# A change to a kernel

A Trainium2 kernel in raw Bass. Each change is traced through the code before it is run; then its result is given, and at the end why.

## The inputs

From the reference program:

~~~python
kernel_name = 'mk_audio_tower_d2_tok_audfeat768_r4_2b9d48'
~~~

The reference program's inputs, by name, type and shape:

~~~text
x: float32 [64, 256, 192]
L0_tok_w: float32 [192, 192]
L0_attn_time_decay: float32 [192]
L0_attn_time_first: float32 [192]
L0_attn_time_mix_k: float32 [1, 1, 192]
L0_attn_time_mix_v: float32 [1, 1, 192]
L0_attn_time_mix_r: float32 [1, 1, 192]
L0_attn_Wk: float32 [192, 192]
L0_attn_Wv: float32 [192, 192]
L0_attn_Wr: float32 [192, 192]
L0_attn_Wo: float32 [192, 192]
L0_ffn_in_weight: float32 [768, 192]
L0_ffn_in_bias: float32 [768]
L0_ffn_out_weight: float32 [768, 192]
L1_attn_Wq: float32 [192, 192]
L1_attn_Wk: float32 [192, 192]
L1_attn_bk: float32 [192]
L1_attn_Wv: float32 [192, 192]
L1_attn_bv: float32 [192]
L1_attn_gq: float32 [192]
L1_attn_gk: float32 [192]
L1_attn_Wo: float32 [192, 192]
L1_attn_bo: float32 [192]
L1_ffn_router_w: float32 [8, 192]
L1_ffn_w1: float32 [8, 192, 768]
L1_ffn_b1: float32 [8, 768]
L1_ffn_w2: float32 [8, 768, 192]
L1_ffn_b2: float32 [8, 192]
~~~

## The kernel

This version passes the check below. Parts that the changes do not touch are left out, as marked.

~~~python
from contextlib import ExitStack
import concourse.bass as bass
from concourse import mybir
ALU = mybir.AluOpType
ACT = mybir.ActivationFunctionType
AX = mybir.AxisListType
F32 = mybir.dt.float32
F32R = mybir.dt.float32r
BF16 = mybir.dt.bfloat16
U32 = mybir.dt.uint32
I32 = mybir.dt.int32
P = 128
# ... lines 13 to 20 left out
    def link(self, ins, alone=None):
        self.n += 1
        ins.then_inc(self.sem, 1)
        self.engine.wait_ge(self.sem, self.base + self.n)
        if alone:
            alone(self.engine)
    def end(self):
        assert self.n == self.per_round, (self.n, self.per_round)
def build_tower(nc, a, out):
    NB, T2, C = a["x"].shape
    T = T2 // 2
    F = a["L0_ffn_upT"].shape[1]
    E = a["L1_ffn_routerT"].shape[1]
    HEADS, HD = 12, C // 12
    KC, CL = 2, C - P
    G = 4
    NG = NB // G
    N = G * T
    SEG, M = G + G // 2, N + N // 2
    SIDES = ((slice(0, G), slice(0, N)), (slice(G, SEG), slice(N, M)))
    FM = F // P
    HJ, HC = 4, HEADS // 4
    ET = 512
    ES = ET // P
    REGION = NB * T + ET
    NF, EH = NB * T * 2 // ET, ET // 2
    NT = NF + E - 1
    MAXT = NB * T // ET
    EARLY = 4
    NFU, NU = NF - EARLY, NT - EARLY
# ... lines 51 to 53 left out
    ROW = INFO + C + CL
    assert T == P and N == 512 and 2 * CL == P and NT > 2 * LB and EARLY == LB
    seen = N * (NG - 1)
    assert 2 * seen >= E * 3 * ET and seen >= (E - 1) * ET
    rows_in = nc.dram_tensor("expert_rows_in", (E * REGION + ET, ROW), F32).ap()
    total = out.rearrange("b p c -> (b p) c")
    b1_columns = nc.dram_tensor("b1_columns", (E * P, FM), F32).ap()
    with ExitStack() as ctx:
        def sb(name, shape, dt=F32):
            return ctx.enter_context(nc.sbuf_tensor(name, shape, dt))
        ps = ctx.enter_context(nc.psum_tensor("ps", [P, 8, 512], F32))
# ... lines 65 to 68 left out
        pad_row = sb("pad_row", [1, E], I32)
# ... lines 70 to 77 left out
        w_k = sg("w_k", [P, KC, C])
        w_k_diag = sg("w_k_diag", [P, P])
        w_v = sg("w_v", [P, KC, C])
        w_v_diag = sg("w_v_diag", [P, P])
        w_r = sg("w_r", [P, KC, C])
        w_r_diag = sg("w_r_diag", [P, P])
# ... lines 84 to 93 left out
        tanh_r = sg("tanh_r", [P, M])
# ... lines 95 to 104 left out
        xr, keep = flat(1), steps(1)
        xk, take = flat(2), flat(2)
        xv, take_v = flat(3), flat(3)
        dT = flat(4)
        tanh_d = buf[5][:, 0:G * C].rearrange("p (t c) -> p t c", c=C)
        k_s = sg("k_s", [P, M])
        v_c = sg("v_c", [P, M])
        hB = sg("hB", [P, G, C])
        hnB = sg("hnB", [P, G, C])
        hTB = sg("hTB", [P, KC, N], F32R)
        hTB_lo = sg("hTB_lo", [P, KC, N], F32R)
        hC = sg("hC", [P, G, C])
        hnC = sg("hnC", [P, G, C])
# ... lines 118 to 127 left out
        hTC = sg("hTC", [P, KC, N])
        before = sg("before", [P, P], BF16)
# ... lines 130 to 133 left out
        region_off = sg("region_off", [P, G, E])
# ... lines 135 to 149 left out
        rstdB = sg("rstdB", [P, G])
        shiftB = sg("shiftB", [P, G])
# ... lines 152 to 154 left out
        rstdC = sg("rstdC", [P, G])
        shiftC = sg("shiftC", [P, G])
# ... lines 157 to 191 left out
        n_seen = sg("n_seen", [P, E])
        begun = sg("begun", [P, 2, NU])
        n_tok = sg("n_tok", [P, E])
        pad_token = sg("pad_token", [P, ES], I32)
        pad_tile = xt[:, :, 0:ROW]
# ... lines 197 to 201 left out
        at = [0, E * MAXT, 2 * E * MAXT, 3 * E * MAXT, 3 * E * MAXT + NU * 2 * E, 3 * E * MAXT + NU * 3 * E]
# ... lines 203 to 248 left out
        names = """tok_in weights_in passed gaps_zeroed ident_ready pool_consts dve_consts
            x_loaded x_diffed dT_psum dT_ready tok_psum tanh_ready
            a_stats a_rstd a_hn a_hT_psum a_hT xr_ready xk_ready xv_ready r_psum k_psum v_psum
            tanh_r_ready k_ready v_ready
            keep_arg keep_ready take_arg take_ready z_ready zexp_ready sy_ready
            oproj_psum h_kept hB_ready
            b_stats b_rstd b_hn b_hT_psum b_hT b_low up_high up_split up_psum hid_ready down_psum hC_ready
            c_stats c_rstd c_hn c_hT_psum c_hT
            res_ready qkv_psum qkv_out qk_stats qk_rstd q_norm k_norm kT_psum kT_ready qT_psum qT_ready
# ... lines 258 to 264 stand in the diff
            d_wkv d_tok d_b d_c d_r d_qk d_v d_route d_init d_table d_exp d_pick d_w2
            p_a p_b p_c p_r p_qk p_count p_tok p_init""".split()
        S = {n: ctx.enter_context(nc.semaphore(n)) for n in names}
# ... lines 268 to 272 left out
        W1_LOADS, BIAS_LOADS = 3, 2
        e_rows_in = [ctx.enter_context(nc.semaphore(f"e_rows_in{b}")) for b in range(LB)]
# ... lines 275 to 280 stand in the diff
            if isinstance(i, int):
                return [i - n if 0 <= i - n < NG else None for n in range(-1, 5)]
            return [i - n for n in range(-1, 5)]
        def rounds(engine, round_):
            for i in range(-1, 5):
                round_(i)
            with engine.Fori(5, NG - 1) as i:
# ... lines 288 to 334 left out
        def compact(bank):
            return ps[:, bank:bank + 2, :].rearrange("p b n -> p (b n)")[:, 2 * N - M:2 * N]
# ... lines 337 to 339 left out
        def _(sp):
            x_view = a["x"].rearrange("b (t two) c -> t b (two c)", two=2)
            sp.dma_start(xt[:, :, :], x_view[:, 0:G, :]).then_inc(S["x_loaded"], 16)
            for dst, src in chunked(w_tok, a["L0_tok_w"]):
                sp.dma_start(dst, src).then_inc(S["tok_in"], 16)
# ... lines 345 to 350 left out
            for dst, src in loads:
                sp.dma_start(dst, src).then_inc(S["weights_in"], 16)
            half = C // 2
# ... lines 354 to 359 left out
            for dst, src in loads[-4:]:
                sp.dma_start(dst, src, allow_slow_non_contiguous=True).then_inc(S["weights_in"], 16)
# ... lines 362 to 371 left out
            for dst, src in later:
                sp.dma_start(dst, src).then_inc(S["weights_in"], 16)
# ... lines 374 to 378 left out
            for dst, src in gaps:
                sp.dma_start(dst, src, allow_slow_non_contiguous=True).then_inc(S["weights_in"], 16)
            sp.dma_start(b1_rows, a["L1_ffn_b1"].rearrange("e (m p) -> (e m) p", p=P)).then_inc(S["b1_in"], 16)
            assert len(loads) + len(later) + len(gaps) == SP_LOADS, (len(loads), len(later), len(gaps))
            def load_x(g):
                sp.wait_ge(S["a_stats"], g)
                sp.dma_start(xt[:, :, :], x_view[:, bass.ds(g * G, G), :]).then_inc(S["x_loaded"], 16)
            total_view = total.rearrange("(b p) c -> p b c", p=T)
            def store_h(g):
                sp.wait_ge(S["hF_ready"], G * (g + 1))
                sp.dma_start(total_view[:, bass.ds(g * G, G), :], resC[:, :, :]).then_inc(S["h_stored"], 16)
# ... lines 390 to 404 left out
            keep_h(NG - 1)
            store_h(NG - 4)
            store_h(NG - 3)
            store_h(NG - 2)
# ... lines 409 to 420 stand in the diff
                    sp.wait_ge(S["e_picked"], j - LB + 1)
                    sp.wait_ge(S["e_xT_psum"], j - LB + 1)
                at = sp.value_load(tile_row[0:1, bass.ds(j, 1)], min_val=0, max_val=E * REGION)
                sp.dma_start(ex[u][:, 0:subtiles(t), :],
                             rows_in[bass.ds(at, rows_of(t)), :].rearrange("(p s) c -> p s c", s=subtiles(t)))\
# ... lines 426 to 428 left out
            def biases_of(t, e):
# ... lines 430 to 432 left out
                sp.dma_start(eb1[u][:, :], b1_columns[bass.ds(e * P, P), :]).then_inc(e_bias[u], 16)
# ... lines 434 to 437 left out
            def load_weights(t):
# ... lines 439 to 443 left out
                sp.dma_start(w1_raw[b][:, 0, :], w1[bass.ds(e * C, CH), :]).then_inc(e_w1[b], 16)
                for half in range(2):
                    sp.dma_start(w1_raw[b][half * CL:(half + 1) * CL, 1, :],
                                 w1[bass.ds(e * C + CH, CL), :]).then_inc(e_w1[b], 16)
# ... lines 448 to 457 left out
            sp.wait_ge(S["first_ready"], 1)
            sp.wait_ge(S["b1_stored"], 16)
            load_weights(early(0))
            sp.wait_ge(S["scattered"], 16 * 2 * G * (NG - 1))
# ... lines 462 to 465 left out
            load_rows(early(3))
# ... lines 467 to 473 stand in the diff
            sp.wait_ge(S["e_added"], added((0, NT - 1), 0))
        @block.tensor
        def _(pe):
# ... lines 477 to 484 left out
            def tokens_out(bank, xT, w):
# ... lines 486 to 488 left out
                def x(n, t, k):
                    at = k * N + (2 * n + t) * T
# ... lines 491 to 504 left out
            def channels_out(bank, w, w_diag, rhs):
                out, half = compact(bank), N // 2
# ... lines 507 to 516 left out
            def tokens_paired(bank, xT, w):
# ... lines 518 to 520 left out
                for n, t in tiles:
                    at = (2 * n + t) * T
                    nc.tensor.matmul(o(n, t), xT[:, at:at + T], w[:, 0, :], start=(t == 0), stop=False)
                for n, t in tiles:
                    at = N + t * T
                    last = nc.tensor.matmul(o(n, t), xT[side(n), at:at + T], w[side(n), 1, :],
                                            start=False, stop=(t == 1))
                return last
            def a_delta(g):
# ... lines 530 to 536 stand in the diff
                pe.wait_ge(S["dT_ready"], g + 1)
                if isinstance(g, int) and g == 0:
                    pe.wait_ge(S["tok_in"], 16 * KC)
                tokens_out(0, dT, w_tok).then_inc(S["tok_psum"], 1)
            def expert_biases():
                pe.wait_ge(S["b1_in"], 16)
                nc.tensor.transpose(ps[0:P, 7, 0:E * FM], b1_rows,
                                    ident[0:E * FM, 0:E * FM]).then_inc(S["b1_psum"], 1)
            def a_hidden(g):
                if isinstance(g, int) and g == 0:
                    expert_biases()
                pe.wait_ge(S["a_hn"], g + 1)
                if not isinstance(g, int) or g > 0:
# ... lines 550 to 570 stand in the diff
                    pe.wait_ge(S["tanh_ready"], ga + 1)
                tokens_paired(0, sy, w_o).then_inc(S["oproj_psum"], 1)
            def b_transposes(g):
                pe.wait_ge(S["b_hn"], g + 1)
                if not isinstance(g, int) or g > 1:
                    pe.wait_ge(S["hF_ready"], G * (g - 1))
                transposes(hnB, 2).then_inc(S["b_hT_psum"], 1)
            def c_transposes(g):
                pe.wait_ge(S["c_hn"], g + 1)
                if not isinstance(g, int) or g > 0:
                    pe.wait_ge(S["exp_ready"], 2 * G * g - 1)
                transposes(hnC, 4).then_inc(S["c_hT_psum"], 1)
# ... lines 583 to 587 left out
            def b_mlp_up(g, m):
                if isinstance(g, int) and g == 0 and m == 0:
                    pe.wait_ge(S["up_split"], 1)
                pe.wait_ge(S["b_low"], g + 1)
                if m >= 2:
                    pe.wait_ge(S["hid_ready"], FM * g + m - 1)
# ... lines 594 to 604 left out
            def b_mlp_down(g, ts):
                pe.wait_ge(S["hid_ready"], FM * g + FM)
                for t in ts:
                    for m in range(FM):
                        last = nc.tensor.matmul(ps[:, 2 + t // 2, (t % 2) * C:(t % 2 + 1) * C],
                                                hid[:, m, t * T:(t + 1) * T], w_down[:, m, :],
                                                start=(m == 0), stop=(m == FM - 1))
                if t == G - 1:
                    last.then_inc(S["down_psum"], 1)
            def c_qkv(g, ts):
                pe.wait_ge(S["c_hT"], g + 1)
                half = C + C // 2
# ... lines 617 to 622 stand in the diff
                        pe.wait_ge(S["qkv_out"], G * g + t - 1)
                    for n in range(2):
                        nc.tensor.matmul(o(t, n), hTC[:, n, t * T:(t + 1) * T], w_qkv[:, n, n, :],
                                         start=True, stop=False)
                    nc.tensor.matmul(o(t, 0)[:, C:half], ones_bf[:, :], b_qkv[:, 0:C // 2], start=False, stop=False)
# ... lines 628 to 639 left out
            def counts(groups):
                pe.wait_ge(S["base_ready"], groups)
                nc.tensor.matmul(ps[:, 7, 0:E], ones_bf[:, :], run_bf[:, :],
                                 start=True, stop=True).then_inc(S["counts_psum"], 1)
            def c_keys(g, gr):
                if gr is not None:
                    pe.wait_ge(S["slots_ready"], gr + 1)
# ... lines 647 to 653 stand in the diff
                if t == 0:
                    pe.wait_ge(S["q_norm"], g + 1)
                    pe.wait_ge(S["kT_ready"], G * g + G)
                else:
                    pe.wait_ge(S["qT_ready"], G * g + t)
                    if gb is not None:
                        pe.wait_ge(S["hC_ready"], gb + 1)
                heads_transposed(7 if t == 0 else 3, qpad, t).then_inc(S["qT_psum"], 1)
            def c_scores(g, t, half):
# ... lines 663 to 666 left out
                else:
                    pe.wait_ge(S["exp_ready"], 2 * (G * g + t - 1) + half + 1)
# ... lines 669 to 674 left out
            def c_values(g, t, gb):
                pe.wait_ge(S["vpad_ready"], G * g + t + 1)
                if t == 0 and gb is not None:
                    pe.wait_ge(S["hC_ready"], gb + 1)
# ... lines 679 to 720 left out
            def e_transposes(t):
                j, u = number(t), t[1]
                pe.wait_ge(e_rows_in[u], (t[0] + 1) * 16)
                if at_least(t, 1):
                    pe.wait_ge(S["x_low"], j)
                    pe.wait_ge(S["e_hid"], FM * (j - 1) + 4)
# ... lines 727 to 731 left out
            def e_up(t):
# ... lines 733 to 736 left out
                if at_least(t, 1):
                    pe.wait_ge(S["e_hid"], FM * j)
                for m in range(FM):
                    if m >= 4:
                        pe.wait_ge(S["e_hid"], FM * j + m - 3)
                    if m == 3 and not at_least(t, 1):
                        pe.wait_ge(S["hF_ready"], G * NG)
# ... lines 744 to 750 left out
            def e_down(t):
                j, b = number(t), t[1] % HB
                pe.wait_ge(S["e_hid"], FM * j + FM)
                pe.wait_ge(S["e_hid_low"], FM * j + FM)
# ... lines 755 to 757 left out
                else:
                    pe.wait_ge(S["counted"], 1)
                for s in range(subtiles(t)):
                    q = slice(s * P, (s + 1) * P)
                    for m in range(FM):
                        nc.tensor.matmul(ps[:, 4 + s, 0:2 * C], h_hi[b][:, m, q], w2_hl[b][:, m, :],
                                         start=(m == 0), stop=False)
# ... lines 765 to 772 stand in the diff
                if gr is not None: c_scores(gr, 3, 0)
                if gr is not None: c_project(gr, 0)
                if gr is not None: c_scores(gr, 3, 1)
                if gr is not None: c_project(gr, 1)
                if last_round(i): e_transposes(early(0))
                if gr is not None: c_values(gr, 2, gc)
                if ga is not None: a_v(ga)
# ... lines 780 to 806 left out
                if gc is not None: c_scores(gc, 0, 1)
                if gb is not None: b_mlp_down(gb, (3,))
                if ga is not None: a_project(ga, gn)
                if gc is not None: c_queries(gc, 1, gb)
                if gc is not None: c_scores(gc, 1, 0)
                if gn is not None: a_hidden(gn)
                if gc is not None: c_scores(gc, 1, 1)
# ... lines 814 to 820 stand in the diff
            pe.wait_ge(S["slots_ready"], NG)
            counts(NG)
# ... lines 823 to 832 left out
        def _(act):
            def two(bank, rows, cols):
                return ps[0:rows, bank:bank + 2, 0:cols]
            def normalise(dst, src, scale, bias, ts):
                for n, t in enumerate(ts):
                    last = nc.scalar.activation(dst(n), src(n), ACT.Identity, bias=bias[:, t:t + 1],
                                                scale=scale[:, t:t + 1])
                return last
            def ln_out(g, name, dst, src, scale, bias):
                act.wait_ge(S[f"{name}_rstd"], g + 1)
                normalise(lambda t: dst[:, t, :], lambda t: src[:, t, :], scale, bias,
                          range(G)).then_inc(S[f"{name}_hn"], 1)
            def a_out(g):
                act.wait_ge(S["a_rstd"], g + 1)
                normalise(lambda t: hnA[:, t * T:(t + 1) * T], lambda t: hA[:, t, 0:P], rstdA, shiftA, range(G))
                normalise(lambda t: hnA[:, N + t % 2 * T + t // 2 * CL:N + t % 2 * T + (t // 2 + 1) * CL],
                          lambda t: hA[:, t, P:C], rstdA, shiftA, range(G)).then_inc(S["a_hn"], 1)
# ... lines 850 to 862 left out
            def c_k_norm(g):
                act.wait_ge(S["qk_rstd"], g + 1)
                normalise(lambda t: kpad[:, t, :, 0:HD], lambda t: heads(qk[:, t, 1, :]), rstd_qk, shift_qk,
                          range(1, 2 * G, 2)).then_inc(S["k_norm"], 1)
# ... lines 867 to 870 left out
            def a_delta(g):
                act.wait_ge(S["dT_psum"], g + 1)
                nc.scalar.activation(dT.rearrange("p (k n) -> p k n", k=KC), two(0, P, N),
                                     ACT.Copy).then_inc(S["dT_ready"], 1)
            def a_scores(g):
                act.wait_ge(S["tok_psum"], g + 1)
                nc.scalar.activation(tanh_d.rearrange("p (h t) c -> p h (t c)", h=2), two(0, P, 2 * C),
                                     ACT.Tanh, scale=0.5).then_inc(S["tanh_ready"], 1)
            def expert_biases():
                act.wait_ge(S["b1_psum"], 1)
                nc.scalar.activation(b1_cols, ps[0:P, 7, 0:E * FM], ACT.Copy).then_inc(S["b1_ready"], 1)
                act.wait_ge(S["b1_ready"], 1)
                act.dma_start(b1_columns.rearrange("(e p) m -> p e m", p=P),
                              b1_cols.rearrange("p (e m) -> p e m", m=FM)).then_inc(S["b1_stored"], 16)
            def a_hidden(g):
                act.wait_ge(S["a_hT_psum"], g + 1)
# ... lines 887 to 901 stand in the diff
            def a_take_exp(g):
                act.wait_ge(S["take_arg"], g + 1)
                nc.scalar.activation(take, take, ACT.Exp).then_inc(S["take_ready"], 1)
            def a_z_exp(g):
                act.wait_ge(S["z_ready"], g + 1)
                nc.scalar.activation(z_s, z_s, ACT.Exp).then_inc(S["zexp_ready"], 1)
            def transposed(g, name, dst, bank):
                act.wait_ge(S[f"{name}_hT_psum"], g + 1)
                nc.scalar.activation(dst[:, :, :], two(bank, P, N), ACT.Copy).then_inc(S[f"{name}_hT"], 1)
            def b_gelu(g, m):
                if isinstance(g, int) and g == 0 and m == 0:
                    act.wait_ge(S["b1_stored"], 16)
                act.wait_ge(S["up_psum"], FM * g + m + 1)
                nc.scalar.activation(hid[:, m, :], ps[:, 2 + m % 2, :], ACT.Gelu,
                                     bias=b_up[:, m:m + 1]).then_inc(S["hid_ready"], 1)
            def c_qkv(g, t):
                act.wait_ge(S["qkv_psum"], G * g + t + 1)
                if not isinstance(g, int) or g > 0:
                    act.wait_ge(S["vpad_ready"], G * (g - 1) + t + 1)
                bank = 4 + 2 * (t % 2)
                nc.scalar.activation(qk[:, t, :, :], two(bank, P, C), ACT.Copy)
                nc.scalar.activation(v_s[:, t, :].rearrange("p (two c) -> p two c", two=2),
                                     ps[:, bank:bank + 2, C:C + C // 2], ACT.Copy).then_inc(S["qkv_out"], 1)
            def c_queries(g, t):
                act.wait_ge(S["qT_psum"], G * g + t + 1)
                nc.scalar.activation(qT[:, t % 2, :], queries_bank(t), ACT.Copy).then_inc(S["qT_ready"], 1)
            def c_exps(g, t, half):
                act.wait_ge(S["max_ready"], 2 * (G * g + t) + half + 1)
# ... lines 930 to 935 left out
            def c_values(g, t):
                act.wait_ge(S["oT_psum"], G * g + t + 1)
                nc.scalar.activation(oT[:, t % 2, 0, :], ps[:, 2, 0:P], ACT.Copy)
                nc.scalar.activation(oT[0:C - P, t % 2, 1, :], ps[0:C - P, 2, P:2 * P],
                                     ACT.Copy).then_inc(S["oT_ready"], 1)
            def r_twice(g):
                act.wait_ge(S["r_hn"], g + 1)
                nc.scalar.activation(hnR_twice, hnR[:, :, CH:C], ACT.Copy).then_inc(S["r_twice"], 1)
            def r_gap(g):
# ... lines 945 to 947 left out
                nc.scalar.activation(rowR[:, :, 0], gap[:, :], ACT.Tanh, scale=-0.5).then_inc(S["egap_ready"], 1)
            def e_weights(t):
                b = t[1] % HB
                act.wait_ge(e_w1[b], uses(t) * 16 * W1_LOADS)
                if at_least(t, HB):
                    act.wait_ge(S["e_up_psum"], FM * (number(t) - HB + 1))
                nc.scalar.activation(w1_hi[b][:, :, :], w1_raw[b][:, :, :], ACT.Copy).then_inc(S["w_high"], 1)
            def e_rows(t):
                b = t[1] % HB
                act.wait_ge(S["e_xT_psum"], number(t) + 1)
                if at_least(t, HB):
                    act.wait_ge(S["e_up_psum"], FM * (number(t) - HB + 1))
                nc.scalar.activation(x_hl[b][:, :, 0:rows_of(t)], ps[:, rows_bank(t):rows_bank(t) + 2, 0:rows_of(t)],
                                     ACT.Copy).then_inc(S["x_high"], 1)
            def e_gelu(t, ms=range(FM)):
                j, u, b, n = number(t), t[1], t[1] % HB, rows_of(t)
                for m in ms:
                    act.wait_ge(S["e_up_psum"], FM * j + m + 1)
# ... lines 966 to 969 left out
                    if at_least(t, 1):
                        act.wait_ge(S["e_hid_low"], FM * (j - 1) + m + 1)
# ... lines 972 to 981 stand in the diff
                if gr is not None: c_residual(gr)
                if gr is not None: c_queries(gr, 0)
                if ga is not None: a_out(ga)
                if gr is not None: c_exps(gr, 0, 0)
                if gr is not None: c_queries(gr, 1)
                if gr is not None: c_exps(gr, 0, 1)
                if ga is not None: a_hidden(ga)
# ... lines 989 to 1039 left out
            for dst, src in loads:
                act.dma_start(dst, src).then_inc(S["weights_in"], 16)
# ... lines 1042 to 1060 left out
        def _(pool):
# ... lines 1062 to 1109 left out
            def r_tokens(g):
# ... lines 1111 to 1114 left out
                if not isinstance(g, int) or g > 0:
# ... lines 1116 to 1118 left out
                tokens.link(nc.gpsimd.tensor_scalar(token_f[:, :], token_f[:, :], float(N), None, ALU.add))
                tokens.end()
# ... lines 1121 to 1128 stand in the diff
                        n = s * G + t
                        nc.gpsimd.indirect_dma_start(
                            rows_in, bass.IndirectOffsetOnAxis(ap=slot_i[:, n:n + 1], axis=0),
                            rowR[:, t, :], None).then_inc(S["scattered"], 16)
            def e_weights(t):
                b = t[1] % HB
                pool.wait_ge(S["w_high"], splits(t))
                if at_least(t, HB):
                    pool.wait_ge(S["e_up_psum"], FM * (number(t) - HB + 1))
# ... lines 1138 to 1150 left out
            def round_(i):
                _, ga, _, gc, gr, gs = stages(i)
# ... lines 1153 to 1168 left out
            pool.wait_ge(S["h_stored"], 16 * NG)
            expert_steps(pool, e_step, 1)
        @block.vector
        def _(dve):
# ... lines 1173 to 1189 left out
            def constants():
# ... lines 1191 to 1217 left out
            tok = Chain(dve, S["d_tok"], 4)
            wkv = Chain(dve, S["d_wkv"], 9)
            lns = {name: Chain(dve, S[f"d_{name}"], 1) for name in "bcr"}
# ... lines 1221 to 1227 stand in the diff
                chain.link(last, stand_alone)
                for t in range(n):
                    last = nc.vector.bn_aggr(mv[:, t, :], st[:, t, :])
                return last
            def a_delta(g):
                dve.wait_ge(S["x_loaded"], 16 * (g + 1))
                nc.vector.tensor_tensor(delta, xt[:, :, 0:C], xt[:, :, C:2 * C],
                                        ALU.subtract).then_inc(S["x_diffed"], 1)
                if isinstance(g, int) and g == 0:
                    zeros()
            def a_tokens(g):
                dve.wait_ge(S["tanh_ready"], g + 1)
                if not isinstance(g, int) or g > 0:
                    dve.wait_ge(S["h_kept"], 16 * g)
                tok.begin(g)
                tok.link(nc.vector.scalar_tensor_tensor(tanh_d, tanh_d, 1.0, delta, ALU.add, ALU.mult))
                tok.link(nc.vector.scalar_tensor_tensor(hA[:, :, :], tanh_d, 0.5, xt[:, :, C:2 * C],
# ... lines 1245 to 1257 stand in the diff
                            chan[:, mix, k:k + 1], hTA[:, segs, 0:T], ALU.mult, ALU.add)
                    last.then_inc(S[name], 1)
            keep_flat = flat(1)
            def a_exponents(g):
                dve.wait_ge(S["k_ready"], g + 1)
# ... lines 1263 to 1268 stand in the diff
                        o_s[:, cols].rearrange("p (g t) -> p g t", t=T)[:, :, 1:T],
                        chan[:, 0, k:k + 1],
# ... lines 1271 to 1273 left out
                nc.vector.tensor_tensor(take, k_s[:, :], o_s[:, 1:M + 1], ALU.subtract).then_inc(S["take_arg"], 1)
            def a_fraction_args(g):
# ... lines 1276 to 1283 left out
            def a_scan_p(g):
                wkv.begin(g, 2)
                dve.wait_ge(S["take_ready"], g + 1)
                dve.wait_ge(S["v_ready"], g + 1)
                wkv.link(nc.vector.tensor_tensor(take_v, take, v_c[:, :], ALU.mult))
                dve.wait_ge(S["keep_ready"], g + 1)
                nc.vector.tensor_tensor_scan(p_s[:, 1:M + 1], keep_flat, take_v, 0.0, ALU.mult, ALU.add)
            def a_scan_q(g):
                wkv.begin(g, 3)
                wkv.link(nc.vector.tensor_tensor_scan(q_s[:, 1:M + 1], keep_flat, take, 0.0, ALU.mult, ALU.add))
            def a_denominator(g):
                wkv.begin(g, 4)
                dve.wait_ge(S["zexp_ready"], g + 1)
                wkv.link(nc.vector.tensor_tensor(keep_flat, z_s, q_s[:, 0:M], ALU.add))
            def a_numerator(g):
                wkv.begin(g, 6)
                wkv.link(nc.vector.tensor_tensor(take_v, z_s, v_c[:, :], ALU.mult))
                wkv.link(nc.vector.tensor_tensor(take_v, take_v, p_s[:, 0:M], ALU.add))
            def a_reciprocal(g, n):
                q = M // 4
                last = nc.vector.reciprocal(keep_flat[:, n * q:(n + 1) * q], keep_flat[:, n * q:(n + 1) * q])
                if n == 3:
                    wkv.begin(g, 5)
                    wkv.link(last)
            def a_gate(g):
                dve.wait_ge(S["tanh_r_ready"], g + 1)
                wkv.begin(g, 8)
                wkv.link(nc.vector.scalar_tensor_tensor(take, tanh_r[:, :], 1.0, take_v, ALU.add, ALU.mult))
                wkv.end()
                nc.vector.tensor_tensor(sy[:, :], take, keep_flat, ALU.mult).then_inc(S["sy_ready"], 1)
            def a_residual(g):
                dve.wait_ge(S["oproj_psum"], g + 1)
                dve.wait_ge(S["h_kept"], 16 * (g + 1))
                nc.vector.scalar_tensor_tensor(
                    hB[:, :, :].rearrange("p (h t) c -> p h (t c)", h=2), ps[:, 0:2, 0:2 * C], 0.5,
                    hA_kept[:, :, :].rearrange("p (h t) c -> p h (t c)", h=2), ALU.mult,
                    ALU.add).then_inc(S["hB_ready"], 1)
# ... lines 1321 to 1325 left out
            def b_mlp_add(g, gc):
# ... lines 1327 to 1334 left out
            def b_stats(g):
                dve.wait_ge(S["hB_ready"], g + 1)
                ln_stats(g, "b", hB, statsB, mvB)
            def c_qk_stats(g):
                dve.wait_ge(S["qkv_out"], G * g + G)
                qkc.begin(g)
                statistics(qkc, lambda n: qk[:, n // 2, n % 2, :], stats_qk, mv_qk, 2 * G).then_inc(S["qk_stats"], 1)
                qkc.end()
            def up_halves():
                dve.wait_ge(S["weights_in"], 16 * N_LOADS)
                nc.vector.tensor_copy(up_hi[:, :, :], up_raw).then_inc(S["up_high"], 1)
                dve.wait_ge(S["up_high"], 1)
                nc.vector.tensor_tensor(up_lo[:, :, :], up_raw, up_hi[:, :, :].bitcast(F32),
                                        ALU.subtract).then_inc(S["up_split"], 1)
            def b_low(g):
                dve.wait_ge(S["b_hT"], g + 1)
                nc.vector.tensor_tensor(hTB_lo[:, :, :], ps[:, 2:4, :], hTB[:, :, :].bitcast(F32),
                                        ALU.subtract).then_inc(S["b_low"], 1)
            def c_keys(g, t):
                dve.wait_ge(S["kT_psum"], G * g + t + 1)
                nc.vector.tensor_tensor(kT[:, t, :].rearrange("p (c k) -> p c k", k=P),
                                        ps[:, 4 + t, 0:HC * P].rearrange("p (c k) -> p c k", k=P),
                                        gamma[:, :].rearrange("p (c o) -> p c o", o=1).to_broadcast([P, HC, P]),
                                        ALU.mult).then_inc(S["kT_ready"], 1)
            def c_max(g, t, half):
                dve.wait_ge(S["scores_psum"], 2 * (G * g + t) + half + 1)
# ... lines 1361 to 1364 left out
            def c_values(g, t):
# ... lines 1366 to 1394 left out
            def pad_fill():
                table.begin(0)
                link = table.link
# ... lines 1398 to 1408 stand in the diff
                link(nc.vector.max_index(most_i[:, :], most_n[:, :], n_seen[:, :]))
# ... lines 1410 to 1412 left out
                nc.vector.tensor_scalar(most_off[:, 0:3], tile_i[0:1, 0:3], float(ET), None, ALU.mult)
# ... lines 1414 to 1423 left out
                nc.vector.scalar_tensor_tensor(tile_row[:, 0:EARLY], expert_of[0:1, 0:EARLY], float(REGION), most_off[:, :],
                                               ALU.mult, ALU.add).then_inc(S["first_ready"], 1)
# ... lines 1426 to 1454 left out
            def r_place(g):
# ... lines 1456 to 1467 left out
                nc.vector.tensor_scalar(rowR[:, :, 1], rowR[:, :, 0], -0.5, 0.5, ALU.mult, ALU.add)
# ... lines 1469 to 1475 stand in the diff
            w2_chain = Chain(dve, S["d_w2"], 1)
# ... lines 1477 to 1486 left out
            def e_low(t, ms=range(FM)):
                j, b, n = number(t), t[1] % HB, rows_of(t)
                for m in ms:
                    dve.wait_ge(S["e_hid"], FM * j + m + 1)
# ... lines 1491 to 1513 left out
            def e_result(t):
# ... lines 1515 to 1526 left out
                exp_chain.end()
# ... lines 1528 to 1535 stand in the diff
                if isinstance(gs, int) and gs == NG - 1:
# ... lines 1537 to 1539 left out
                if isinstance(gs, int) and gs == NG - 1:
# ... lines 1541 to 1552 left out
                if gb is not None: a_gate(gb)
                if gr is not None: c_max(gr, 0, 0)
                if gn is not None: a_delta(gn)
                if gr is not None: c_max(gr, 0, 1)
                if gc is not None: b_mlp_add(gc, gr)
                if gb is not None: a_residual(gb)
                if gr is not None: c_max(gr, 1, 0)
# ... lines 1560 to 1566 stand in the diff
                if gr is not None: c_values(gr, 1)
                if last_round(i): e_weights(early(0))
                if gr is not None: c_max(gr, 3, 0)
                if gr is not None: c_attn_add(gr, 0)
                if gr is not None: c_values(gr, 2)
# ... lines 1572 to 1580 left out
                if ga is not None: a_scan_q(ga)
                if gc is not None: c_qk_stats(gc)
                if gb is not None: b_low(gb)
                if ga is not None: a_denominator(ga)
            rounds(dve, round_)
# ... lines 1586 to 1591 stand in the diff
            link(nc.vector.scalar_tensor_tensor(n_tok[:, :], taken[:, 0, :], float(-ET), n_tok[:, :], ALU.mult, ALU.add))
            def per(ap, n, shape):
                return ap.rearrange("p (o e) -> p o e" if n else "p (e o) -> p e o", o=1).to_broadcast(shape)
            link(nc.vector.tensor_scalar(n_less[:, :], n_tok[:, :], float(-EH), None, ALU.add))
            nc.vector.tensor_tensor(over[:, :, :], per(n_tok[:, :], 0, [P, E, MAXT]), mth[:, :, :], ALU.is_gt)
# ... lines 1597 to 1646 left out
            dve.sem_inc(S["table_ready"], 1)
# ... lines 1648 to 1700 left out
~~~

## The check

Each version is built for the chip and then run in the instruction-level simulator with its race detector on. The run must end, and the outputs must be finite and agree with the reference within bounds. A version can fail by a data race, a semaphore race, a deadlock, NaN or inf, wrong values, a read of memory that it has not written, or a refusal by the build. The simulator fills memory that was never written with NaN and refuses most reads of bytes that still belong to an earlier tile.

## Change 1, to the kernel above

~~~diff
--- before.py
+++ after.py
@@ -258,7 +258,7 @@
             scores_psum max_ready exp_ready vpad_ready oT_psum oT_ready aproj_psum hF_ready h_stored
             r_stats r_rstd r_hn r_hT_psum r_hT r_twice
             logits_psum picked_ready base_ready tokens_ready place_psum gap_ready egap_ready slots_ready scattered
-            counts_psum pad_tile_ready pads_ready pads_stored first_ready counted table_ready
+            counts_psum pad_tile_ready pads_ready pads_stored seen first_ready counted table_ready
             b1_in b1_psum b1_ready b1_stored
             w_high w_low w2_split e_xT_psum x_high x_low e_up_psum e_hid e_hid_low e_down_psum
             e_picked e_y e_added
@@ -275,6 +275,16 @@
         block = ctx.enter_context(nc.Block())
         def stand_alone(engine):
             engine.sem_inc(S["passed"], 1)
+        def filling(g):
+            return isinstance(g, int) and g < 3
+        def fill_round(i):
+            return isinstance(i, int) and 0 <= i < 3
+        def after_fill(i):
+            return isinstance(i, int) and i == 3
+        def wkv_banks(g):
+            if not filling(g):
+                return dict(r=0, k=0, v=0)
+            return dict(r=4, k=0, v=6) if g < 2 else dict(r=6, k=0, v=0)
         def queries_bank(t):
             return ps[:, 7 if t == 0 else 3, 0:HC * P]
         def stages(i):
@@ -409,12 +419,6 @@
             sp.wait_ge(S["pad_tile_ready"], 1)
             sp.dma_start(rows_in[E * REGION:E * REGION + ET, :].rearrange("(p s) c -> p s c", s=ES),
                          pad_tile).then_inc(S["pads_stored"], 16)
-            sp.wait_ge(S["pads_ready"], 1)
-            for e in range(E):
-                at = sp.value_load(pad_row[0:1, e:e + 1], min_val=e * REGION, max_val=(e + 1) * REGION - 2 * ET)
-                for half in range(2):
-                    sp.dma_start(rows_in[bass.ds(at + half * ET, ET), :].rearrange("(p s) c -> p s c", s=ES),
-                                 pad_tile).then_inc(S["pads_stored"], 16)
             def load_rows(t):
                 j, u = number(t), t[1]
                 if at_least(t, LB):
@@ -467,7 +471,12 @@
             load_biases(early(2))
             store_h(NG - 1)
             load_weights(early(3))
-            sp.wait_ge(S["pads_stored"], 16 * (2 * E + 1))
+            sp.wait_ge(S["pads_ready"], 1)
+            for e in range(E):
+                at = sp.value_load(pad_row[0:1, e:e + 1], min_val=e * REGION, max_val=(e + 1) * REGION - ET)
+                sp.dma_start(rows_in[bass.ds(at, ET), :].rearrange("(p s) c -> p s c", s=ES),
+                             pad_tile).then_inc(S["pads_stored"], 16)
+            sp.wait_ge(S["pads_stored"], 16 * (E + 1))
             sp.wait_ge(S["scattered"], 16 * 2 * G * NG)
             sp.wait_ge(S["table_ready"], 1)
             expert_steps(sp, e_step, EARLY)
@@ -530,7 +539,9 @@
                 pe.wait_ge(S["x_diffed"], g + 1)
                 if isinstance(g, int) and g == 0:
                     pe.wait_ge(S["ident_ready"], 1)
-                if not isinstance(g, int) or g > 0:
+                if isinstance(g, int) and 0 < g < 3:
+                    pe.wait_ge(S["k_ready"], g)
+                elif not isinstance(g, int) or g > 0:
                     pe.wait_ge(S["v_ready"], g)
                 transposes(xt, 0).then_inc(S["dT_psum"], 1)
             def a_scores(g):
@@ -550,21 +561,22 @@
                     pe.wait_ge(S["hB_ready"], g)
                 transposes_paired(hnA, 0).then_inc(S["a_hT_psum"], 1)
             def a_r(g):
+                pe.wait_ge(S["xr_ready"], g + 1)
+                channels_out(wkv_banks(g)["r"], w_r, w_r_diag, xr).then_inc(S["r_psum"], 1)
+            def a_k(g):
                 if isinstance(g, int) and g == 0:
                     pe.wait_ge(S["weights_in"], 16 * N_LOADS)
                     pe.wait_ge(S["pool_consts"], 1)
                     pe.wait_ge(S["dve_consts"], 1)
                     pe.wait_ge(S["b1_ready"], 1)
-                pe.wait_ge(S["xr_ready"], g + 1)
-                channels_out(0, w_r, w_r_diag, xr).then_inc(S["r_psum"], 1)
-            def a_k(g):
                 pe.wait_ge(S["xk_ready"], g + 1)
-                pe.wait_ge(S["tanh_r_ready"], g + 1)
-                channels_out(0, w_k, w_k_diag, xk).then_inc(S["k_psum"], 1)
+                if not filling(g):
+                    pe.wait_ge(S["tanh_r_ready"], g + 1)
+                channels_out(wkv_banks(g)["k"], w_k, w_k_diag, xk).then_inc(S["k_psum"], 1)
             def a_v(g):
                 pe.wait_ge(S["xv_ready"], g + 1)
                 pe.wait_ge(S["k_ready"], g + 1)
-                channels_out(0, w_v, w_v_diag, xv).then_inc(S["v_psum"], 1)
+                channels_out(wkv_banks(g)["v"], w_v, w_v_diag, xv).then_inc(S["v_psum"], 1)
             def a_project(g, ga):
                 pe.wait_ge(S["sy_ready"], g + 1)
                 if ga is not None:
@@ -617,6 +629,8 @@
                 def o(t, n):
                     return ps[:, 4 + 2 * (t % 2) + n, 0:half]
                 for t in ts:
+                    if t == 1 and isinstance(g, int) and g == 0:
+                        pe.wait_ge(S["tanh_r_ready"], 3)
                     if t == 1 and (not isinstance(g, int) or g > 0):
                         pe.wait_ge(S["exp_ready"], 2 * G * g)
                     if t >= 2:
@@ -647,7 +661,7 @@
                 pe.wait_ge(S["k_norm"], g + 1)
                 if isinstance(gr, int) and gr == NG - 2:
                     counts(gr + 1)
-                    pe.wait_ge(S["pads_ready"], 1)
+                    pe.wait_ge(S["seen"], 1)
                 for t in range(G):
                     heads_transposed(4 + t, kpad, t).then_inc(S["kT_psum"], 1)
             def c_queries(g, t, gb=None):
@@ -765,8 +779,44 @@
                         last = nc.tensor.matmul(ps[:, 4 + s, 0:C], h_lo[b][:, m, q], w2_hl[b][:, m, 0:C],
                                                 start=False, stop=(m == FM - 1))
                 last.then_inc(S["e_down_psum"], 1)
+            def fill(gn, ga, gb, gc):
+                if gc is not None: c_transposes(gc)
+                a_k(ga)
+                a_r(ga)
+                if ga < 2: a_delta(gn)
+                if gb is not None: b_transposes(gb)
+                a_v(ga)
+                if gc is not None: c_qkv(gc, (0, 1))
+                if ga == 2: a_delta(gn)
+                if gc is not None: c_qkv(gc, (2, 3))
+                if gb is not None:
+                    b_mlp_up(gb, 0)
+                    b_mlp_up(gb, 1)
+                a_scores(gn)
+                if gb is not None:
+                    for m in range(2, FM):
+                        b_mlp_up(gb, m)
+                if gc is not None: c_keys(gc, None)
+                if gb is not None: b_mlp_down(gb, (0, 1))
+                if gc is not None: c_queries(gc, 0)
+                if gb is not None: b_mlp_down(gb, (2,))
+                if gc is not None: c_scores(gc, 0, 0)
+                if gc is not None: c_scores(gc, 0, 1)
+                if gb is not None: b_mlp_down(gb, (3,))
+                a_project(ga, gn)
+                if gc is not None: c_queries(gc, 1, gb)
+                if gc is not None: c_scores(gc, 1, 0)
+                a_hidden(gn)
+                if gc is not None:
+                    c_scores(gc, 1, 1)
+                    c_queries(gc, 2, gb)
+                    c_values(gc, 0, gb)
+                    c_scores(gc, 2, 0)
+                    a_r(gn)
+                    c_scores(gc, 2, 1)
             def round_(i):
                 gn, ga, gb, gc, gr, _ = stages(i)
+                if fill_round(i): return fill(gn, ga, gb, gc)
                 if gr is not None: c_queries(gr, 3, gc)
                 if ga is not None: a_k(ga)
                 if gr is not None: c_values(gr, 1, gc)
@@ -814,7 +864,7 @@
                 if gc is not None: c_queries(gc, 2, gb)
                 if gc is not None: c_values(gc, 0, gb)
                 if gc is not None: c_scores(gc, 2, 0)
-                if gn is not None: a_r(gn)
+                if gn is not None and not filling(gn): a_r(gn)
                 if gc is not None: c_scores(gc, 2, 1)
             rounds(pe, round_)
             e_transposes(early(2))
@@ -887,15 +937,15 @@
                 nc.scalar.activation(hTA[:, :, 1:T + 1], compact(0).rearrange("p (s t) -> p s t", t=T),
                                      ACT.Copy).then_inc(S["a_hT"], 1)
             def a_gate(g):
-                if isinstance(g, int) and g == 0:
+                act.wait_ge(S["r_psum"], g + 1)
+                nc.scalar.activation(tanh_r[:, :], compact(wkv_banks(g)["r"]), ACT.Tanh, scale=0.5).then_inc(S["tanh_r_ready"], 1)
+            def a_kv(g, name, dst):
+                if isinstance(g, int) and g == 0 and name == "k":
                     expert_biases()
                     act.wait_ge(S["weights_in"], 16 * N_LOADS)
                     act.wait_ge(S["dve_consts"], 1)
-                act.wait_ge(S["r_psum"], g + 1)
-                nc.scalar.activation(tanh_r[:, :], compact(0), ACT.Tanh, scale=0.5).then_inc(S["tanh_r_ready"], 1)
-            def a_kv(g, name, dst):
                 act.wait_ge(S[f"{name}_psum"], g + 1)
-                nc.scalar.activation(dst[:, :], compact(0), ACT.Copy).then_inc(S[f"{name}_ready"], 1)
+                nc.scalar.activation(dst[:, :], compact(wkv_banks(g)[name]), ACT.Copy).then_inc(S[f"{name}_ready"], 1)
             def a_keep_exp(g):
                 act.wait_ge(S["keep_arg"], g + 1)
                 nc.scalar.activation(keep[:, :, 1:T], keep[:, :, 1:T], ACT.Exp).then_inc(S["keep_ready"], 1)
@@ -972,10 +1022,39 @@
                     nc.scalar.activation(h_full[:, m, 0:n], ps[:, m % 4, 0:n], ACT.Gelu, bias=eb1[u][:, m:m + 1])
                     nc.scalar.activation(h_hi[b][:, m, 0:n], ps[:, m % 4, 0:n], ACT.Gelu,
                                          bias=eb1[u][:, m:m + 1]).then_inc(S["e_hid"], 1)
+            def fill(gn, ga, gb, gc):
+                if ga == 0: a_scores(ga)
+                if gc is not None: b_gelu(gc, 4)
+                if gc is not None: b_gelu(gc, 5)
+                a_out(ga)
+                a_hidden(ga)
+                if gc is not None: ln_out(gc, "c", hnC, hC, rstdC, shiftC)
+                if gc is not None: transposed(gc, "c", hTC, 4)
+                if gb is not None: ln_out(gb, "b", hnB, hB, rstdB, shiftB)
+                a_kv(ga, "k", k_s)
+                a_gate(ga)
+                if ga < 2: a_delta(gn)
+                if gb is not None: transposed(gb, "b", hTB, 2)
+                a_kv(ga, "v", v_c)
+                a_take_exp(ga)
+                a_keep_exp(ga)
+                if gc is not None: c_qkv(gc, 0)
+                if gc is not None: c_qkv(gc, 1)
+                if ga == 2: a_delta(gn)
+                if gc is not None: c_qkv(gc, 2)
+                if gc is not None: c_qkv(gc, 3)
+                a_z_exp(ga)
+                if gb is not None: b_gelu(gb, 0)
+                if gb is not None: b_gelu(gb, 1)
+                a_scores(gn)
+                if gc is not None: c_k_norm(gc)
+                if gb is not None: b_gelu(gb, 2)
+                if gb is not None: b_gelu(gb, 3)
             def round_(i):
                 gn, ga, gb, gc, gr, gs = stages(i)
+                if fill_round(i): return fill(gn, ga, gb, gc)
                 if gs is not None: r_gap(gs)
-                if ga is not None: a_scores(ga)
+                if ga is not None and not after_fill(i): a_scores(ga)
                 if gc is not None: b_gelu(gc, 4)
                 if gc is not None: b_gelu(gc, 5)
                 if gr is not None: c_q_norm(gr)
@@ -1121,8 +1200,6 @@
             def r_scatter(g):
                 pool.wait_ge(S["slots_ready"], g + 1)
                 pool.wait_ge(S["r_twice"], g + 1)
-                if isinstance(g, int) and g == NG - 1:
-                    pool.wait_ge(S["pads_stored"], 16 * (2 * E + 1))
                 stand_alone(pool)
                 for s in range(2):
                     for t in range(G):
@@ -1221,7 +1298,7 @@
             qkc = Chain(dve, S["d_qk"], 1)
             vch = Chain(dve, S["d_v"], G)
             route = Chain(dve, S["d_route"], 7)
-            table = Chain(dve, S["d_table"], 37)
+            table = Chain(dve, S["d_table"], 36)
             def statistics(chain, src, st, mv, n):
                 for t in range(n):
                     last = nc.vector.bn_stats(st[:, t, :], src(t))
@@ -1245,13 +1322,12 @@
                                                         ALU.mult, ALU.add))
                 statistics(tok, lambda t: hA[:, t, :], statsA, mvA, G).then_inc(S["a_stats"], 1)
             def a_mix(g):
-                if isinstance(g, int) and g == 0:
-                    constants()
                 dve.wait_ge(S["a_hT"], g + 1)
                 tok.begin(g, 3)
                 tok.link(nc.vector.tensor_tensor(diff, hTA[:, :, 1:T + 1], hTA[:, :, 0:T], ALU.subtract))
                 tok.end()
-                for mix, dst, name in ((4, xr, "xr_ready"), (2, xk, "xk_ready"), (3, xv, "xv_ready")):
+                mixes = ((4, xr, "xr_ready"), (2, xk, "xk_ready"), (3, xv, "xv_ready"))
+                for mix, dst, name in (mixes[1], mixes[0], mixes[2]) if filling(g) else mixes:
                     for k, (segs, cols) in enumerate(SIDES):
                         last = nc.vector.scalar_tensor_tensor(
                             dst[:, cols].rearrange("p (g t) -> p g t", t=T), diff[:, segs, :],
@@ -1263,6 +1339,8 @@
                 wkv.begin(g)
                 wkv.link(nc.vector.tensor_tensor_scan(o_s[:, 1:M + 1], decay[:, :, :].rearrange("p g t -> p (g t)"),
                                                       k_s[:, :], 0.0, ALU.add, ALU.max))
+                if filling(g):
+                    dve.wait_ge(S["r_psum"], g + 1)
                 for k, (segs, cols) in enumerate(SIDES):
                     nc.vector.scalar_tensor_tensor(
                         keep[:, segs, 1:T],
@@ -1398,11 +1476,10 @@
                 dve.wait_ge(S["a_stats"], NG)
                 link(nc.vector.memset(pad_tile, 0.0))
                 nc.vector.tensor_copy(pad_tile[:, :, 4], pad_token[:, :]).then_inc(S["pad_tile_ready"], 1)
-            def pad_rows():
+            def count_seen():
                 dve.wait_ge(S["counts_psum"], 1)
-                table.link(nc.vector.tensor_copy(n_seen[:, :], ps[:, 7, 0:E]))
-                nc.vector.tensor_tensor(pad_row[:, :], n_seen[0:1, :], region_off[0:1, 0, :],
-                                        ALU.add).then_inc(S["pads_ready"], 1)
+                nc.vector.tensor_copy(n_seen[:, :], ps[:, 7, 0:E]).then_inc(S["seen"], 1)
+                dve.wait_ge(S["seen"], 1)
             def first_tiles():
                 link = table.link
                 link(nc.vector.max(most_n[:, :], n_seen[:, :]))
@@ -1469,7 +1546,7 @@
                 nc.vector.tensor_copy(slot_i[:, :], slot_f[:, :]).then_inc(S["slots_ready"], 1)
                 route.end()
                 if isinstance(g, int) and g == NG - 2:
-                    pad_rows()
+                    count_seen()
                     first_tiles()
             pick_chain = Chain(dve, S["d_pick"], 2)
             exp_chain = Chain(dve, S["d_exp"], RESULT_LINKS)
@@ -1528,8 +1605,30 @@
                 nc.vector.tensor_tensor(ey[b][:, 0:n, :], ey[b][:, 0:n, :],
                                         eweight[u][:, 0:n].rearrange("p (s o) -> p s o", o=1)
                                         .to_broadcast([P, n, C]), ALU.mult).then_inc(S["e_y"], 1)
+            def fill(gn, ga, gb, gc):
+                if gb is not None:
+                    for n in range(4):
+                        a_reciprocal(gb, n)
+                a_tokens(ga)
+                if gb is not None: a_numerator(gb)
+                if gb is not None: a_gate(gb)
+                if ga == 0: constants()
+                a_delta(gn)
+                if gc is not None: b_mlp_add(gc, None)
+                if gb is not None: a_residual(gb)
+                if gb is not None: b_stats(gb)
+                a_mix(ga)
+                if ga == 0: up_halves()
+                a_exponents(ga)
+                a_fraction_args(ga)
+                if gb is not None: b_low(gb)
+                a_scan_p(ga)
+                a_scan_q(ga)
+                if gc is not None: c_qk_stats(gc)
+                a_denominator(ga)
             def round_(i):
                 gn, ga, gb, gc, gr, gs = stages(i)
+                if fill_round(i): return fill(gn, ga, gb, gc)
                 if gb is not None: a_reciprocal(gb, 0)
                 if gb is not None: a_reciprocal(gb, 1)
                 if gb is not None: a_reciprocal(gb, 2)
@@ -1560,7 +1659,6 @@
                 if gr is not None: c_max(gr, 1, 1)
                 if gr is not None: c_values(gr, 0)
                 if ga is not None: a_mix(ga)
-                if isinstance(ga, int) and ga == 0: up_halves()
                 if gr is not None: c_max(gr, 2, 0)
                 if gb is not None: b_stats(gb)
                 if gr is not None: c_max(gr, 2, 1)
@@ -1586,6 +1684,9 @@
             link = table.link
             dve.wait_ge(S["counts_psum"], 2)
             nc.vector.tensor_copy(n_tok[:, :], ps[:, 7, 0:E]).then_inc(S["counted"], 1)
+            dve.wait_ge(S["counted"], 1)
+            nc.vector.tensor_tensor(pad_row[:, :], n_tok[0:1, :], region_off[0:1, 0, :],
+                                    ALU.add).then_inc(S["pads_ready"], 1)
             e_rows(early(2))
             e_low(early(1), (0, 1, 2))
             dve.wait_ge(S["counted"], 1)
~~~

### Trace

1. Hunks in order.
- `names`: adds semaphore `seen`.
- Helpers: `filling`, `fill_round`, `after_fill`, `wkv_banks` (g 0,1: r banks 4-5, k 0-1, v 6-7; g 2: r 6-7, k and v 0-1; else 0-1).
- SP: pad stores leave the middle and move after `load_weights(early(3))`. There is now one ET block per expert, with `max_val=(e+1)*REGION-ET` and `pads_stored` 16*(E+1).
- PE: `a_delta` waits `k_ready` for g 1,2. `a_r`/`a_k` swap the start waits. `c_qkv` waits `tanh_r_ready` 3, `c_keys` waits `seen`. A `fill` order covers rounds 0..2, and `a_r(gn)` is skipped for g<3.
- ACT: bank choice, start waits moved to k, a `fill`, `a_scores(3)` skipped in round 3.
- Pool: `r_scatter` drops its `pads_stored` wait.
- DVE: table chain 36, `constants` and `up_halves` moved, mix order k,r,v, an added `r_psum` wait, `count_seen`, a `fill`, `pad_row` from `n_tok`.

2. Chain count. The old `pad_rows` used one `table.link`; `count_seen` uses none and raises `seen` itself. 37-1=36 agrees. `first_tiles` reads `n_seen` after `wait_ge(S["seen"], 1)`.

3. Are the pads in range and enough? `n_tok` is at most NB*T, so `at` is at most e*REGION+NB*T = (e+1)*REGION-ET, which is the new `max_val`. The block then ends at (e+1)*REGION. A tile that starts below `n_tok` passes it by less than ET rows, so ET pad rows cover it. `pads_stored` receives 1+E stores, and SP waits for 16*(E+1).

4. Does a pad store race a scatter? Before, pads began at `n_seen`, and the last group's rows had to land over them, hence Pool's wait. Now `pad_row` is `n_tok + region_off`, past every token of every group, so scatter rows and pad rows are disjoint. Early rows, taken from the tokens already seen, lie below `n_tok` too. SP waits for both sets before `expert_steps`.

5. Is `pad_row` built safely? `n_tok` is copied with an increment on `counted`, which DVE waits on before reading. The later rewrite of `n_tok` is behind it on DVE's in-order queue. SP waits `pads_ready` before `value_load`. DVE reaches that point after `counts_psum` 2, and PE issues that after its rounds, before it needs any row that follows the pads. No cycle appears.

6. Is `xt` held longer? `pad_tile` is a view of `xt`, now read late. The early SP loads had no pad wait before either, so they likely do not overlap it. Pool's later work did have one through `r_scatter`; whether a Pool output shares those bytes stands in left-out lines.

7. Bank 7 at `c_keys`: `counts` writes 7, DVE reads it and raises `seen`, PE waits `seen`, then writes banks 4..7. The old role of `pads_ready` is kept.

8. Stage counts. Round -1 issues delta, scores and hidden of group 0, with no `a_r(0)`. Fill 0: k0, r0, delta 1, v0. Fill 1: k1, r1, delta 2, v1. Fill 2: k2, r2, v2, delta 3, then `a_r(3)`, since gc=0 there. Round 3 issues k3 and `a_r(4)`. Each r runs once. ACT `a_scores`: 0 and 1 in fill 0, 2 in fill 1, 3 in fill 2, skipped in round 3. Each runs once.

9. Banks 0-1. k0 follows `xk_ready` 1, hence `a_hT` 1, hence ACT's read. Delta 1 waits `k_ready` 1; r and v are elsewhere. Delta 3 falls to the `elif` and waits `v_ready` 3, as v2 is in bank 0. v2 itself waits `k_ready` 3.

10. Banks 4-7. v0 uses 7, where the biases were; `b1_ready` was waited in `a_k(0)`. r1 into 4-5: `xr_ready` 2 follows DVE's `a_gate(0)`, which waited `tanh_r_ready` 1. v1 into 6-7: `xv_ready` 2 follows `a_scan_p(0)`, which waited `v_ready` 1. r2 into 6-7 likewise follows `v_ready` 2. `c_transposes(0)` into 4-5 follows `c_hn` 1, and ACT issues that after its read of r1; ACT is strict FIFO. `c_qkv(0)` at t=1 needs 6-7 and waits `tanh_r_ready` 3. These closures hold under the Trainium skill's PSUM page, which wants ordering per bank and quadrant.

11. Shared SBUF. `keep` overlays `xr`. `k_ready` no longer implies r is done, and the new `dve.wait_ge(S["r_psum"], g + 1)` stands before `keep` is written. `take` overlays `xk`, closed by `k_ready`; `take_v` overlays `xv`, closed by `v_ready`. `tanh_r(1)` is written after `r_psum` 2, after DVE's gate 0 completed in its link. `k_s` and `v_c` have their last readers before the next mix.

12. `dT` (flat(4)) of groups 1 and 2 is now written after k and r only, not v. If `diff` shared that buffer, the xv mix could race it. The line that places `diff` is left out, so no fault can be claimed.

13. Does a cycle arise at i=2? DVE: tokens 2, numerator/gate 1, delta 3, mlp_add 0, residual and stats 1, mix 2, exponents, args, low 1, scans, qk stats 0, denominator. ACT: gelu 4,5 of 0, hidden 2, c out, b out, k, gate, b transposed, v, exps, qkv 0,1, delta 3, qkv 2,3, z exp, gelus. PE: c transposes, k, r, b transposes, v, qkv(0,1), delta 3, qkv(2,3), up, scores 3. `b_low(1)` needs `b_hT` 2, which needs `b_hn` 2, supplied before k. `qkv` at t=2 waits `qkv_out` 1, which ACT issues before delta 3. Take and keep exps need `k_ready` and `r_psum` only. All meet.

14. Pool's round order is left out. DVE's fill keeps statistics in the order a, c, b, qk, as the old round does. ACT's need of `b_rstd` before `c_qkv` is therefore consistent with a Pool that follows that order.

15. Startup: `constants()` now precedes `a_delta(1)` and `a_mix(0)`. `a_k(0)` waits `dve_consts`, and ACT runs `expert_biases` before `k_psum`, so `b1_ready` arrives. `up_halves` still follows `a_mix(0)`.

16. Weighing. The riskiest new accesses are the `keep` write over `xr`, closed by the `r_psum` wait, and `c_qkv(0)` at t=1, closed by `tanh_r_ready` 3. The left-out buffer placement and Pool order are residual risk. The forecast is a pass.

Verdict before the run: it passes the check (chance of passing: 77 in 100).

### Result

The version failed with a data race.

~~~text
RaceCondition: Single-core race (core 0)
WRITE(n_tok) without proper synchronization with prior op READ(n_tok) which is DVE instruction #2091, but this WRITE is only synchronized with DVE instructions through #2090.
Prior Instruction I-10662 : DVE TensorTensor wait:S[counted]>=1 out=[dt.int32@pad_row_set:[[8, 1], [1, 8]]] in=[dt.float32@n_tok_set:[[8, 1], [1, 8]], dt.float32@region_off_set:[[32, 1], [1, 8]]] op=AluOpType.add  update:S[pads_ready]++1
Current Instruction I-10673 : DVE TensorScalarPtr wait:S[counted]>=1 out=[dt.float32@n_tok_set:[[8, 128], [1, 8]]] in=[dt.float32@taken_set:[[16, 128], [1, 8]], -512, dt.float32@n_tok_set:[[8, 128], [1, 8]]] op0=AluOpType.mult reverse0=False op1=AluOpType.add reverse1=False apply_transpose=False is_tensor_scalar_addr=False is_scalar_tensor_tensor=True is_tensor_tensor_scan=False negate_second_output=False  update:S[d_table]++1
~~~

## Trying a fix

The message names two DVE instructions. TensorTensor I-10662, DVE instruction #2091, reads n_tok to form pad_row and raises pads_ready. I-10673 is the in-place `scalar_tensor_tensor(n_tok[:, :], taken[:, 0, :], float(-ET), n_tok[:, :], ...)` and writes n_tok, yet is synchronized with DVE only through #2090. Its wait is `counted` >= 1, which the earlier `tensor_copy` into n_tok raises: that orders the write after the copy, not after the added reader. The change set this off by placing the pad_row read between the copy and the rewrite. Step 5 relied on the in-order queue, which does not give completion here. A repair can make the rewrite wait for the pad_row read. `pads_ready` already marks exactly that, and a wait beside the second `counted` wait leaves the early expert work ahead of it. The other added read, n_seen in `first_tiles`, already follows the `seen` wait.

~~~diff
--- before.py
+++ after.py
@@ -1691,4 +1691,5 @@
             e_low(early(1), (0, 1, 2))
             dve.wait_ge(S["counted"], 1)
+            dve.wait_ge(S["pads_ready"], 1)
             link(nc.vector.scalar_tensor_tensor(n_tok[:, :], taken[:, 0, :], float(-ET), n_tok[:, :], ALU.mult, ALU.add))
             def per(ap, n, shape):
~~~

The rewrite of n_tok now follows completion of the pad_row read. `pads_ready` is raised once, by an earlier DVE instruction whose own waits are already met, so the wait can neither deadlock nor change a chain count. What remains is what the first fault may hide: the late pad stores still read xt through pad_tile, and left-out lines may reuse those bytes. The rounds before this point ran without a report, so a pass is the likelier end. Chance of passing: 77 in 100.

The patched version passed the check.

The run confirms that the wait on `pads_ready` closes the reported pair, and the check reports no second fault; the patched version was not run on a chip. The patch cures the fault and gives up no part of the change. The `counted` wait beside it is now redundant, since the `pad_row` read itself waited for `counted`. "The other added read, n_seen in `first_tiles`" is false: that read stood there before the change.

## Why change 1 failed

The rule comes from the message: a later write on VectorE needs a wait or an explicit drain that covers the earlier read, and queue order does not count. Before the change the `counted` wait was enough, because `pad_row` was computed from `n_seen`, and the only access to `n_tok` printed in the tail ahead of the rewrite was the copy into it.

On a chip harm is unlikely, though no run shows it (not run). The Trainium skill's PSUM page calls the VectorE queue strict FIFO. Its VectorE page describes a DRAIN after every op, though a next op that is not held starts earlier. That page's measured same-engine hazard is a read after a write, whereas this pair is a write after a read. `e_rows(early(2))` and `e_low(early(1), (0, 1, 2))` also stand between the two.

The trace in hindsight. The forecast of a pass for change 1 was wrong. Step 5 went wrong: "The later rewrite of `n_tok` is behind it on DVE's in-order queue." It took issue order as completion order for a write after a read, without asking which semaphore covers the new reader. The printed code showed the gap, and the kernel's habit of passing dependent DVE operations through `Chain.link`, which waits after each increment, was a further sign.

Step 10's use of ACT's order is a different case and is not refuted. PE's `c_transposes(0)` waits for `c_hn`, which an ACT instruction later than the read of r1 raises, and the message counts synchronization with an engine "through" an instruction number, so earlier instructions are covered. The trace named no fault. Its residual risks, buffer placement and Pool's order, brought no report in the run of the patched version.

To carry over. When a change adds a reader of a buffer that the same engine later overwrites, check that a wait before the overwrite names a semaphore raised by that reader or by something ordered after it, or that an explicit drain stands between the two; under this checker an older increment and in-order issue do not order the pair.
